# A change to a kernel

A Trainium2 kernel in raw Bass for eight cores. Each change is traced through the code before it is run; then its result is given, and at the end why.

## The inputs

The reference program's inputs, by name, type and shape, before any split over the cores:

~~~text
x: float32 [4, 512, 512]
ctx_1024: float32 [4, 512, 256]
L0_xattn_in_proj_w: float32 [512, 256]
L0_xattn_conv_w: float32 [512, 4]
L0_xattn_conv_b: float32 [512]
L0_xattn_x_proj_w: float32 [48, 512]
L0_xattn_dt_proj_w: float32 [512, 16]
L0_xattn_dt_proj_b: float32 [512]
L0_xattn_A_log: float32 [512, 16]
L0_xattn_D: float32 [512]
L0_ffn_lut: float32 [16]
L0_ffn_gate_idx: int32 [1376, 512]
L0_ffn_up_idx: int32 [1376, 512]
L0_ffn_down_idx: int32 [512, 1376]
~~~

## The kernel

This version passes the check below. Parts that the changes do not touch are left out, as marked.

~~~python
from contextlib import ExitStack
import concourse.bass as bass
import concourse.mybir as mybir
ALU = mybir.AluOpType
ACT = mybir.ActivationFunctionType
AX = mybir.AxisListType
F32 = mybir.dt.float32
F16 = mybir.dt.float16
I32 = mybir.dt.int32
I16 = mybir.dt.int16
P = 128
EPS = 1e-5
INTER = 1376
CORES = 8
def mamba_ffn(nc, ctx_t, x_gate, x_own, win_t, conv_w, conv_b, xproj_t, dt_t, dt_b, a_log, d_skip, lut_rep, shape_c,
              idx_gu, idx_dn, out):
    DM, L = ctx_t.shape
    DI = win_t.shape[1]
    DS = a_log.shape[1]
    DR = dt_t.shape[0]
    KC = conv_w.shape[1]
    NX = xproj_t.shape[1]
    TO, HID = x_own.shape
    ET, KM, TT, ST = DI // P, DM // P, TO // P, HID // P
    OWN = L - TO
    NLUT = 16
    NPAIR = NLUT // 2
    HALF = P // 2
    KG = HID // HALF
    JT = -(-INTER // P)
    NH = 2 * JT
    JD = 5
    NS = NH + JD
    TREE = JT - JD
    GRP = 2
    NGRP = DS // GRP
    DEC_RING = 3
    FAR, EVEN = 2, 6
    HSLOTS = 4
    YSLOTS = 3
    RING = 4
    ACT_LINES = (5, 3, 1, 6, 2, 4, 0)
    LINES = len(ACT_LINES)
    PLANES = NLUT // 2
    def rows(j):
        return min(P, INTER - j * P)
    def width(s):
        return KG * rows(s // 2) if s < NH else 2 * HID
    def gu_col(s):
        return sum(width(t) for t in range(s))
    def units(s):
        return [(c, min(512, width(s) - c)) for c in range(0, width(s), 512)]
    def unit_no(s):
        return sum(len(units(t)) for t in range(s))
    b_d = nc.dram_tensor("b_scratch", [DS, L], F32, kind="Internal").ap()
    ctx = ExitStack()
    with ctx:
        def sem(name):
            return ctx.enter_context(nc.semaphore(name))
        def sb(name, shape, dt=F32, stack=ctx):
            return stack.enter_context(nc.sbuf_tensor(name, shape, dt))
        bank = [ctx.enter_context(nc.psum_tensor(f"bank{i}", [P, 512], F32)) for i in range(8)]
        w_gu = sb("w_gu", [P, 2 * KG * INTER], F16)
        idx_d = sb("idx_d", [P, TREE, HID], I16)
        delta = sb("delta", [P, ET, L])
        du = sb("du", [P, ET, L])
        x1 = sb("x1", [P, TT, HID])
        gz = sb("gz", [P, TT, DI])
        acc_d = sb("acc_d", [P, TT, DI])
        z_t = sb("z_t", [P, TT, DI])
        ct = sb("ct", [P, TT, DS])
        neg_a = sb("neg_a", [P, ET, DS])
        cw = sb("cw", [P, ET, KC])
        vec = sb("vec", [P, 3, ET])
        halves = sb("halves", [P, 2 * ET + 1])
        cb_half, d_half, keep_half = halves[:, 0:ET], halves[:, ET:2 * ET], halves[:, 2 * ET:2 * ET + 1]
        consts = sb("consts", [P, 2 * P + 2])
        ident, stripe = consts[:, 0:P], consts[:, P:2 * P]
        below, keep = consts[:, 2 * P:2 * P + 1], consts[:, 2 * P + 1:2 * P + 2]
# ... lines 80 to 84 left out
        lut_parts = sb("lut_parts", [P, PLANES, 2])
        table = sb("table", [P, PLANES, P], F16)
# ... lines 87 to 97 left out
        zn = x1[:].rearrange("p a (b t) -> p (a b) t", t=TO)
        z_tanh = z_t[:].rearrange("p a (b t) -> p (a b) t", t=TO)
# ... lines 100 to 103 left out
            d_diag = sb("d_diag", [P, ET, P], stack=before)
            u_sb = sb("u_sb", [P, ET, L], stack=before)
            v_half = sb("v_half", [P, ET, L], stack=before)
            v_tanh = sb("v_tanh", [P, ET, L], stack=before)
# ... lines 108 to 110 left out
            xdbl = sb("xdbl", [NX, L], stack=before)
# ... lines 112 to 119 left out
            b_rows = sb("b_rows", [P, 2, GRP, L], stack=scanning)
# ... lines 121 to 139 left out
        names = """warm_ready cw_loaded cb_loaded vec_loaded consts_loaded lut_loaded xg_loaded proj_loaded
            x_loaded
            idxd_loaded half_ready halves_ready proj_half pad_zero setup_act diag_ready skip_diag lut_step table_ready xp_ready xpad_ready v_ready
            vh_ready u_ready xdbl_ready xdbl_copied dt_ready abs_ready relu_ready exp_ready w_ready t_ready ln_ready
            lnt_ready delta_ready du_ready ctt_ready ct_ready ud_ready ud_copied zstat zpow zn_ready ztanh_ready
            gz_ready gzt_ready gz_copied b_stored idx_cast planes_ready unit_ready unit_copied db_done dec_done scan_done
            ht_ready yp_ready y_even y_odd merged accd_done x1_ready fin_stat npow xn_ready xnt_ready xhi_ready
            xsub_ready xlo_ready negi_ready
            bit0_ready masks_ready pairs_act line_seven picked level wdhi_ready wdlo_ready gu_ready tanh_ready q_ready
            hs_ready hhi_ready hlo_ready dn_ready out_ready out_stored""".split()
        S = {name: sem(name) for name in names}
        idx_loaded = [sem(f"idx_loaded{i}") for i in range(2)]
        in_loaded = [sem(f"in_loaded{k}") for k in range(KM)]
        conv_step = [sem(f"conv_step{i}") for i in range(2)]
        b_loaded = [sem(f"b_loaded{i}") for i in range(2)]
        block = ctx.enter_context(nc.Block())
        DEC_BANK = (0, 1, 2)
        CONV_BANK = (7, 3, 4, 5)
        CONV_PE = 2
        XP_ORDER = (2, 0, 3, 1)
        U_ORDER = (2, 3, 0, 1)
        V_COUNT = {2: 1, 3: 2, 0: 4, 1: 6}
        WARM = 9
        GU_BANK = (7, 0, 1, 2)
        OUT_BANK = (3, 4)
        TURN_BANK = (3, 4)
        DECAY_BANK = (5, 6, 7)
        IN_SCAN = 2
        SCAN_STEPS = [min(NS, IN_SCAN + (n * (NS - IN_SCAN)) // (DS - 1)) for n in range(DS + 1)]
        assert SCAN_STEPS[DS] == NS
        GATES = ((), (0,), (1, 2), (3, 4), (5, 6), (7, 8), (9,), (10,))
        assert TREE == 6 and [j for g in GATES for j in g] == list(range(JT))
        def idx_count(s):
            return sum(16 if t < NH else 32 for t in range(s % 2, s + 1, 2))
        def decay_bank(n, et):
            return bank[DECAY_BANK[(n * ET + et) % DEC_RING]]
        @block.sync
        def _(sp):
            def load_idx(s):
                if s >= 2:
                    sp.wait_ge(S["idx_cast"], s - 1)
                if s < NH:
                    w = width(s)
                    sp.dma_start(idx_in[:, s % 2, 0:w], idx_gu[:, gu_col(s):gu_col(s) + w])\
                        .then_inc(idx_loaded[s % 2], 16)
                else:
                    j = s - NH
                    for side in range(2):
                        sp.dma_start(idx_in[side * HALF:(side + 1) * HALF, s % 2, :].rearrange("p (a h) -> p a h", a=2),
                                     idx_dn[:, j * HID:(j + 1) * HID].rearrange("(a p) h -> p a h", a=2))\
                            .then_inc(idx_loaded[s % 2], 16)
            for k in range(KM):
                sp.dma_start(ctx_sb[:, k, :], ctx_t[k * P:(k + 1) * P, :]).then_inc(in_loaded[k], 16)
                sp.dma_start(win_sb[:, k, :], win_t[k * P:(k + 1) * P, :]).then_inc(in_loaded[k], 16)
            sp.dma_start(xproj_sb[:], xproj_t.rearrange("(t p) k -> p t k", p=P)).then_inc(S["proj_loaded"], 16)
            sp.dma_start(dt_sb[:], dt_t).then_inc(S["proj_loaded"], 16)
            sp.wait_ge(in_loaded[KM - 1], 32)
            sp.dma_start(xg_sb[:], x_gate.rearrange("(s p) h -> p s h", p=P)).then_inc(S["xg_loaded"], 16)
            load_idx(0)
            load_idx(1)
            load_idx(2)
            sp.wait_ge(S["xdbl_copied"], 1)
            sp.dma_start(b_d, xdbl[DR:DR + DS, :]).then_inc(S["b_stored"], 16)
            sp.wait_ge(S["b_stored"], 16)
            sp.wait_ge(S["xp_ready"], ET)
            for g in range(NGRP):
                if g >= 2:
                    for s in range(SCAN_STEPS[(g - 2) * GRP], SCAN_STEPS[(g - 1) * GRP]):
                        if s + 2 < NS:
                            load_idx(s + 2)
                    sp.wait_ge(S["db_done"], (g - 1) * GRP)
                sp.dma_start(b_rows[:, g % 2], b_d[g * GRP:(g + 1) * GRP, :].partition_broadcast(P))\
                    .then_inc(b_loaded[g % 2], 16)
                if g == 1:
                    load_idx(3)
            for s in range(SCAN_STEPS[DS - 2 * GRP], NS - 2):
                load_idx(s + 2)
            sp.wait_ge(S["idx_cast"], NS)
            sp.dma_start(out_sb[:], x_own.rearrange("(c p) h -> p c h", p=P)).then_inc(S["x_loaded"], 16)
            for tt in range(TT):
                sp.wait_ge(S["out_ready"], tt + 1)
                sp.dma_start(out[tt * P:(tt + 1) * P, :], out_sb[:, tt, :]).then_inc(S["out_stored"], 16)
            sp.wait_ge(S["out_stored"], TT * 16)
        @block.gpsimd
        def _(pool):
            pool.memset(half[:], -0.5).then_inc(S["half_ready"], 1)
            for et in range(ET):
                pool.memset(xpad[:, et, 0:KC - 1], 0.0).then_inc(S["pad_zero"], 1)
            pool.wait_ge(S["consts_loaded"], 16)
            pool.tensor_scalar(keep_half, keep, 0.5, 1.0, ALU.mult, ALU.mult).then_inc(S["halves_ready"], 1)
            pool.wait_ge(S["cb_loaded"], 16)
            pool.tensor_scalar(cb_half, vec[:, 0, :], 0.5, 1.0, ALU.mult, ALU.mult).then_inc(S["halves_ready"], 1)
            pool.wait_ge(S["proj_loaded"], 32)
            pool.tensor_scalar(xproj_sb[:], xproj_sb[:], 0.5, 1.0, ALU.mult, ALU.mult).then_inc(S["proj_half"], 1)
            pool.wait_ge(S["vec_loaded"], 48)
            pool.tensor_scalar(d_half, vec[:, 2, :], 0.5, 1.0, ALU.mult, ALU.mult).then_inc(S["halves_ready"], 1)
            pool.tensor_scalar(neg_ident[:], ident, -1.0, 1.0, ALU.mult, ALU.mult).then_inc(S["negi_ready"], 1)
            pool.wait_ge(S["zstat"], ST + 3)
            pool.wait_ge(S["half_ready"], 1)
            pool.tensor_tensor(zsc[:, 2, :], zsc[:, 0, :], half[:], ALU.pow).then_inc(S["zpow"], 1)
            pool.wait_ge(S["zpow"], 1)
            pool.tensor_scalar(zsc[:, 3, :], zsc[:, 2, :], 0.5, 1.0, ALU.mult, ALU.mult).then_inc(S["zpow"], 1)
            pool.wait_ge(S["zpow"], 2)
            for st in range(ST):
                pool.tensor_scalar(zn[:, st, :], xg_sb[:, st, 0:TO], zsc[:, 1, st:st + 1], zsc[:, 3, st:st + 1],
                                   ALU.add, ALU.mult).then_inc(S["zn_ready"], 1)
            pool.dma_start(idx_d[:], idx_dn[:, JD * HID:].rearrange("p (j h) -> p j h", j=TREE)).then_inc(S["idxd_loaded"], 16)
            def state(n):
                g = n // GRP
                if n == 1:
                    pool.wait_ge(S["db_done"], 1)
                else:
                    pool.wait_ge(S["planes_ready"], PLANES * SCAN_STEPS[n - 1])
                if n % GRP == 0:
                    pool.wait_ge(b_loaded[g % 2], 16 * (g // 2 + 1))
                if n >= HSLOTS:
                    pool.wait_ge(S["ht_ready"], (n - HSLOTS + 1) * TT)
                pool.tensor_tensor(h[:, n % HSLOTS], du[:],
                                   b_rows[:, g % 2, n % GRP:n % GRP + 1, :].to_broadcast([P, ET, L]),
                                   ALU.mult).then_inc(S["db_done"], 1)
            def add(n):
                pool.wait_ge(S["yp_ready"], (n + 1) * TT)
                if n == 0:
                    pool.wait_ge(S["ud_copied"], TT)
                if n % 2 == 0:
                    if n >= 2:
                        pool.wait_ge(S["y_even"], 16 * (n // 2))
                    pool.dma_start(acc_d[:], y_part[:, n % YSLOTS], accum_op=ALU.add).then_inc(S["y_even"], 16)
                else:
                    if n >= 5:
                        pool.wait_ge(S["y_odd"], 16 * ((n - 3) // 2))
                    pool.dma_start(z_t[:], y_part[:, n % YSLOTS], accum_op=ALU.add).then_inc(S["y_odd"], 16)
            def merge():
                pool.wait_ge(S["yp_ready"], (DS - 1) * TT)
                pool.wait_ge(S["planes_ready"], PLANES * NS)
                pool.wait_ge(S["y_odd"], 16 * (DS // 2 - 2))
                pool.tensor_tensor(z_t[:], z_t[:], y_part[:, (DS - 2) % YSLOTS], ALU.add).then_inc(S["merged"], 1)
                pool.wait_ge(S["merged"], 1)
                pool.wait_ge(S["y_even"], 16 * (DS // 2 - 1))
                pool.tensor_tensor(acc_d[:], acc_d[:], z_t[:], ALU.add).then_inc(S["merged"], 1)
            for n in range(1, DS):
                if n == DS - 1:
                    add(n - 2)
                state(n)
# ... lines 284 to 291 left out
        def _(act):
            act.dma_start(cw[:], conv_w.rearrange("(t p) k -> p t k", p=P)).then_inc(S["cw_loaded"], 16)
            act.dma_start(consts[:], shape_c).then_inc(S["consts_loaded"], 16)
            act.dma_start(lut_in[:], lut_rep).then_inc(S["lut_loaded"], 16)
            act.preload_act_table_set("exp_and_others")
            with nc.allow_non_contiguous_dma(reason="512 numbers each"):
                act.dma_start(vec[:, 0, :], conv_b.rearrange("(t p) -> p t", p=P)).then_inc(S["cb_loaded"], 16)
                act.wait_ge(in_loaded[KM - 1], 32)
                act.dma_start(vec[:, 1, :], dt_b.rearrange("(t p) -> p t", p=P)).then_inc(S["vec_loaded"], 16)
                act.dma_start(vec[:, 2, :], d_skip.rearrange("(t p) -> p t", p=P)).then_inc(S["vec_loaded"], 16)
            act.dma_start(neg_a[:], a_log.rearrange("(t p) n -> p t n", p=P)).then_inc(S["vec_loaded"], 16)
            def copy_units(s):
                for i, (c, w) in enumerate(units(s)):
                    k = unit_no(s) + i
                    act.wait_ge(S["unit_ready"], k + 1)
                    if s < NH:
                        act.copy(w_gu[:, gu_col(s) + c:gu_col(s) + c + w], bank[DEC_BANK[k % 3]][:, 0:w])\
                            .then_inc(S["unit_copied"], 1)
                    else:
                        r = slice(i * HALF, (i + 1) * HALF)
                        act.copy(wd_hi[r, s - NH, :], bank[DEC_BANK[k % 3]][0:HALF, :])
                        act.copy(wd_lo[r, s - NH, :], bank[DEC_BANK[k % 3]][HALF:P, :]).then_inc(S["unit_copied"], 1)
            def cast(s):
                act.wait_ge(idx_loaded[s % 2], idx_count(s))
                if s >= 2:
                    act.wait_ge(S["planes_ready"], (s - 1) * PLANES)
                w = width(s)
                act.activation(idx_s[:, s % 2, 0:w], idx_in[:, s % 2, 0:w], ACT.Identity, bias=below)\
                    .then_inc(S["idx_cast"], 1)
            def decay(r):
                n, et = r // ET, r % ET
                if r >= DEC_RING:
                    act.wait_ge(S["scan_done"], r - DEC_RING + 1)
                if n == 0:
                    act.wait_ge(S["delta_ready"], et + 1)
                act.activation(decay_bank(n, et)[:], delta[:, et, :], ACT.Exp,
                               scale=neg_a[:, et, n:n + 1]).then_inc(S["dec_done"], 1)
            def weigh(n):
                m = n - YSLOTS
                if n == 0:
                    act.wait_ge(S["ct_ready"], 1)
                if n == 1:
                    act.wait_ge(S["gz_ready"], 1)
                    part = z_t
                else:
                    part = y_part[:, n % YSLOTS]
                if m >= 0 and m % 2 == 0:
                    act.wait_ge(S["y_even"], 16 * (m // 2 + 1))
                if m >= 3 and m % 2 == 1:
                    act.wait_ge(S["y_odd"], 16 * ((m - 1) // 2))
                for tt in range(TT):
                    act.wait_ge(S["ht_ready"], n * TT + tt + 1)
                    act.mul(part[:, tt, :], bank[TURN_BANK[tt]][:], ct[:, tt, n:n + 1]).then_inc(S["yp_ready"], 1)
            for i, et in enumerate(XP_ORDER):
                act.wait_ge(S["xp_ready"], i + 1)
                act.copy(xpad[:, et, KC - 1:], bank[3 + et][:]).then_inc(S["xpad_ready"], 1)
            act.wait_ge(S["consts_loaded"], 16)
            act.wait_ge(S["halves_ready"], 2)
            for i, et in enumerate(U_ORDER):
                if et < CONV_PE:
                    act.wait_ge(S["v_ready"], et + 1)
                    act.activation(delta[:, et, :], bank[CONV_BANK[et]][:], ACT.Identity, bias=vec[:, 0, et:et + 1])\
                        .then_inc(S["vh_ready"], 1)
                    act.activation(v_tanh[:, et, :], bank[CONV_BANK[et]][:], ACT.Tanh, scale=0.5,
                                   bias=cb_half[:, et:et + 1]).then_inc(S["vh_ready"], 1)
                else:
                    act.wait_ge(conv_step[et - CONV_PE], KC)
                    act.activation(v_tanh[:, et, :], delta[:, et, :], ACT.Tanh, scale=0.5).then_inc(S["vh_ready"], 1)
                if i == 1:
                    cast(0)
                    act.wait_ge(S["vec_loaded"], 48)
                    act.activation(neg_a[:], neg_a[:], ACT.Exp).then_inc(S["setup_act"], 1)
                    act.wait_ge(S["setup_act"], 1)
                    act.mul(neg_a[:], neg_a[:], -1.0).then_inc(S["setup_act"], 1)
            act.preload_act_table_set("natural_log_exp_and_others")
            act.wait_ge(S["halves_ready"], 3)
            for et in range(ET):
                act.mul(d_diag[:, et, :], ident, d_half[:, et:et + 1]).then_inc(S["skip_diag"], 1)
            act.wait_ge(S["xdbl_ready"], 1)
            act.copy(xdbl[:], bank[6][0:NX, :]).then_inc(S["xdbl_copied"], 1)
            cast(1)
            for et in range(ET):
                act.wait_ge(S["dt_ready"], et + 1)
                act.wait_ge(S["u_ready"], U_ORDER.index(et) + 1)
                act.activation(v_half[:, et, :], bank[CONV_BANK[et]][:], ACT.Abs, bias=vec[:, 1, et:et + 1])\
# ... lines 377 to 379 left out
                act.wait_ge(S["abs_ready"], et + 1)
                act.activation(v_half[:, et, :], v_half[:, et, :], ACT.Exp, scale=-1.0).then_inc(S["exp_ready"], 1)
                act.wait_ge(S["exp_ready"], et + 1)
                act.activation(du[:, et, :], v_half[:, et, :], ACT.Ln, bias=1.0).then_inc(S["ln_ready"], 1)
            act.wait_ge(S["ctt_ready"], 1)
            act.copy(ct[:], bank[6][:, 0:TT * NX].rearrange("p (t k) -> p t k", k=NX)[:, :, DR + DS:NX])\
                .then_inc(S["ct_ready"], 1)
            copy_units(0)
            cast(2)
            act.wait_ge(S["ct_ready"], 1)
            for r in range(DEC_RING):
                decay(r)
            for tt in range(TT):
                act.wait_ge(S["ud_ready"], tt + 1)
                act.copy(acc_d[:, tt, :], bank[TURN_BANK[tt]][:]).then_inc(S["ud_copied"], 1)
            copy_units(1)
            cast(3)
            act.preload_act_table_set("exp_and_others")
            for n in range(DS):
                for r in range(n * ET + DEC_RING, (n + 1) * ET):
                    decay(r)
                if n == 0:
                    act.wait_ge(S["zn_ready"], ST)
                    act.activation(z_tanh, zn, ACT.Tanh).then_inc(S["ztanh_ready"], 1)
                if n == 1:
                    for tt in range(TT):
                        act.wait_ge(S["gzt_ready"], tt + 1)
                        act.copy(gz[:, tt, :], bank[TURN_BANK[tt]][:]).then_inc(S["gz_copied"], 1)
                if n:
                    for s in range(SCAN_STEPS[n - 1], SCAN_STEPS[n]):
# ... lines 410 to 412 left out
                if n + 1 < DS:
                    for r in range((n + 1) * ET, (n + 1) * ET + DEC_RING):
                        decay(r)
                    weigh(n)
            def lines(j):
                act.wait_ge(S["bit0_ready"], j + 1)
                if j < 2:
                    act.wait_ge(S["ht_ready"], (DS - 2 + 2 * j) * TT)
                for k in ACT_LINES:
                    if j >= 2 and k == 6:
                        act.wait_ge(S["picked"], 2 * (j - 1))
                    if j >= 2 and k == 4:
                        act.wait_ge(S["level"], j - 1)
                    if j >= 2 and k == 0:
                        act.wait_ge(S["wdlo_ready"], j - 1)
                    act.activation(pair[:, j % 2, k, :], bit0[:, j % 2, :], ACT.Identity, scale=lut_d[:, k:k + 1],
                                   bias=lut_all[:, 2 * k:2 * k + 1]).then_inc(S["pairs_act"], 1)
            def high_down(j):
                act.wait_ge(S["level"], j + 1)
                if j == 0:
                    act.wait_ge(S["scan_done"], DS * ET)
                    act.wait_ge(S["merged"], 2)
                act.copy(wd_hi[:, JD + j, :], pair[:, j % 2, 0, :]).then_inc(S["wdhi_ready"], 1)
            def gate(j):
                r = rows(j)
                act.wait_ge(S["gu_ready"], j + 1)
                if j >= RING:
                    act.wait_ge(S["q_ready"], j - RING + 1)
                act.activation(g_tanh[0:r, j % RING, :], bank[GU_BANK[j % 4]][0:r, 0:TO], ACT.Tanh,
                               scale=tanh_scale[0:r, :]).then_inc(S["tanh_ready"], 1)
            def high_h(j):
                r = rows(j)
                act.wait_ge(S["hs_ready"], j + 1)
                act.copy(h_hi[0:r, j, :], q_gate[0:r, j % RING, :]).then_inc(S["hhi_ready"], 1)
# ... lines 447 to 472 left out
        def _(dve):
# ... lines 474 to 493 left out
            dve.tensor_scalar(lut_s[:], lut_in[:], lut_i[:, 1:2].bitcast(F32), 2.0 ** 10, ALU.mult, ALU.mult)\
                .then_inc(step, 1)
            dve.tensor_scalar(tanh_scale, lut_i[:, 0:1].bitcast(F32), 2.0 ** -19, None, ALU.mult).then_inc(step, 1)
            dve.tensor_scalar(sc[:, 4:5], lut_i[:, 0:1].bitcast(F32), lut_i[:, 0:1].bitcast(F32), None, ALU.mult)\
                .then_inc(step, 1)
            dve.wait_ge(step, 7)
            dve.tensor_scalar(out_scale, sc[:, 4:5], lut_i[:, 0:1].bitcast(F32), 2.0 ** -5, ALU.mult, ALU.mult)\
                .then_inc(step, 1)
            twos = lut_all.rearrange("p (j two) -> p j two", two=2)
            dve.tensor_tensor(lut_d[:], twos[:, :, 1], twos[:, :, 0], ALU.subtract).then_inc(step, 1)
            dve.tensor_copy(lut_hi16[:], lut_half).then_inc(step, 1)
            dve.wait_ge(step, 10)
            dve.tensor_copy(lut_parts[:, :, 0], lut_hi16[:]).then_inc(step, 1)
            dve.wait_ge(step, 11)
            dve.tensor_tensor(lut_parts[:, :, 1], lut_half, lut_parts[:, :, 0], ALU.subtract).then_inc(step, 1)
            def planes(s):
                w = width(s)
                dve.wait_ge(S["idx_cast"], s + 1)
                if s >= 2:
                    dve.wait_ge(S["unit_ready"], unit_no(s - 1))
                for q in range(PLANES):
                    dve.tensor_scalar(plane[:, s % 2, q, 0:w], idx_s[:, s % 2, 0:w], float(q), None,
                                      ALU.is_equal).then_inc(S["planes_ready"], 1)
            def take(i):
                et = U_ORDER[i]
                dve.wait_ge(S["vh_ready"], V_COUNT[et])
                dve.scalar_tensor_tensor(u_sb[:, et, :], v_tanh[:, et, :], 1.0, delta[:, et, :],
                                         ALU.add, ALU.mult).then_inc(S["u_ready"], 1)
            dve.wait_ge(S["pad_zero"], ET)
            dve.wait_ge(S["cb_loaded"], 16)
            for et in range(CONV_PE, ET):
                dve.wait_ge(S["xpad_ready"], XP_ORDER.index(et) + 1)
                dve.tensor_scalar(delta[:, et, :], xpad[:, et, 0:L], cw[:, et, 0:1], vec[:, 0, et:et + 1],
                                  ALU.mult, ALU.add).then_inc(conv_step[et - CONV_PE], 1)
                for k in range(1, KC):
                    dve.wait_ge(conv_step[et - CONV_PE], k)
                    dve.scalar_tensor_tensor(delta[:, et, :], xpad[:, et, k:k + L], cw[:, et, k:k + 1],
                                             delta[:, et, :], ALU.mult, ALU.add).then_inc(conv_step[et - CONV_PE], 1)
            take(0)
            take(1)
            dve.wait_ge(step, 12)
            dve.tensor_tensor(table[:].rearrange("p q (two c) -> p (q two) c", two=2),
                              stripe[:, 0:HALF].unsqueeze(1).broadcast_to([P, 2 * PLANES, HALF]),
                              lut_parts[:].rearrange("p q two -> p (q two)").unsqueeze(2)
                              .broadcast_to([P, 2 * PLANES, HALF]), ALU.mult).then_inc(S["table_ready"], 1)
            planes(0)
            take(2)
            take(3)
            dve.wait_ge(S["xg_loaded"], 16)
            for st in range(ST):
                dve.bn_stats(stats[:, st, :], xg_sb[:, st, :]).then_inc(S["zstat"], 1)
            dve.wait_ge(S["zstat"], ST)
            for st in range(ST):
                m = dve.bn_aggr(mv[:, st, :], stats[:, st, :])
            m.then_inc(S["zstat"], 1)
            dve.wait_ge(S["zstat"], ST + 1)
            dve.tensor_scalar(zsc[:, 0, :], mv[:, :, 1], EPS, None, ALU.add).then_inc(S["zstat"], 1)
            dve.tensor_scalar(zsc[:, 1, :], mv[:, :, 0], -1.0, None, ALU.mult).then_inc(S["zstat"], 1)
            planes(1)
            def rounding(et):
                dve.wait_ge(S["exp_ready"], et + 1)
                dve.tensor_scalar(v_tanh[:, et, :], v_half[:, et, :], 1.0, None, ALU.add).then_inc(S["w_ready"], 1)
                dve.wait_ge(S["w_ready"], et + 1)
                dve.scalar_tensor_tensor(v_tanh[:, et, :], v_tanh[:, et, :], 1.0, v_half[:, et, :],
                                         ALU.subtract, ALU.subtract).then_inc(S["t_ready"], 1)
            def finish_delta(et):
                dve.wait_ge(S["t_ready"], et + 1)
                dve.wait_ge(S["relu_ready"], et + 1)
                dve.tensor_tensor(delta[:, et, :], delta[:, et, :], v_tanh[:, et, :], ALU.subtract)\
                    .then_inc(S["lnt_ready"], 1)
                dve.wait_ge(S["ln_ready"], et + 1)
                dve.wait_ge(S["lnt_ready"], et + 1)
                dve.tensor_tensor(delta[:, et, :], delta[:, et, :], du[:, et, :], ALU.add)\
                    .then_inc(S["delta_ready"], 1)
            def delta_u(et):
                dve.wait_ge(S["delta_ready"], et + 1)
                dve.scalar_tensor_tensor(du[:, et, OWN:], delta[:, et, OWN:], 0.5, u_sb[:, et, OWN:],
                                         ALU.mult, ALU.mult).then_inc(S["du_ready"], 1)
                dve.scalar_tensor_tensor(du[:, et, 0:OWN], delta[:, et, 0:OWN], keep_half, u_sb[:, et, 0:OWN],
                                         ALU.mult, ALU.mult).then_inc(S["du_ready"], 1)
            dve.wait_ge(S["halves_ready"], 1)
            rounding(0)
            for et in range(ET):
                if et + 1 < ET:
                    rounding(et + 1)
                finish_delta(et)
                if et:
                    delta_u(et - 1)
            delta_u(ET - 1)
            dve.wait_ge(S["du_ready"], 2 * ET)
            dve.wait_ge(S["ud_ready"], TT)
            dve.wait_ge(b_loaded[0], 16)
            dve.tensor_tensor(h[:, 0], du[:], b_rows[:, 0, 0:1, :].to_broadcast([P, ET, L]), ALU.mult)\
                .then_inc(S["db_done"], 1)
            def scans(n):
                dve.wait_ge(S["db_done"], n + 1)
                for et in range(ET):
                    dve.wait_ge(S["dec_done"], n * ET + et + 1)
                    dve.tensor_tensor_scan(h[:, n % HSLOTS, et, :], decay_bank(n, et)[:],
                                           h[:, n % HSLOTS, et, :], 0.0, ALU.mult, ALU.add).then_inc(S["scan_done"], 1)
            def last_output(n):
                dve.wait_ge(S["merged"], 2)
                dve.wait_ge(S["ct_ready"], 1)
                for tt in range(TT):
                    dve.wait_ge(S["ht_ready"], n * TT + tt + 1)
                    dve.scalar_tensor_tensor(acc_d[:, tt, :], bank[TURN_BANK[tt]][:], ct[:, tt, n:n + 1],
                                             acc_d[:, tt, :], ALU.mult, ALU.add).then_inc(S["accd_done"], 1)
            for n in range(DS):
                scans(n)
                if n == 0:
                    dve.wait_ge(S["ztanh_ready"], 1)
                    dve.scalar_tensor_tensor(zn, z_tanh, 1.0, zn, ALU.add, ALU.mult).then_inc(S["gz_ready"], 1)
                for s in range(SCAN_STEPS[n], SCAN_STEPS[n + 1]):
                    planes(s)
            def lowest_bit(j):
                if j == 0:
                    dve.wait_ge(S["idxd_loaded"], 16)
                    dve.wait_ge(S["db_done"], DS)
                if j >= 2:
                    dve.wait_ge(S["pairs_act"], (j - 1) * LINES)
                dve.tensor_scalar(bit0[:, j % 2, :], idx_d[:, j, :], 1, None, ALU.bitwise_and)\
                    .then_inc(S["bit0_ready"], 1)
            def line_seven(j):
                dve.wait_ge(S["bit0_ready"], j + 1)
                if j < 2:
                    dve.wait_ge(S["ht_ready"], (DS - 2 + 2 * j) * TT)
                else:
                    dve.wait_ge(S["picked"], 2 * (j - 2) + 1)
                dve.tensor_scalar(pair[:, j % 2, NPAIR - 1, :], bit0[:, j % 2, :], lut_d[:, NPAIR - 1:NPAIR],
                                  lut_all[:, NLUT - 2:NLUT - 1], ALU.mult, ALU.add).then_inc(S["line_seven"], 1)
            def low_down(j):
                dve.wait_ge(S["wdhi_ready"], j + 1)
                dve.tensor_tensor(wd_lo[:, JD + j, :], pair[:, j % 2, 0, :], wd_hi[:, JD + j, :], ALU.subtract)\
                    .then_inc(S["wdlo_ready"], 1)
            def mask(j, i):
                if j >= 1:
                    if i < 2:
                        dve.wait_ge(S["picked"], 2 * (j - 1) + i + 1)
                    else:
                        dve.wait_ge(S["level"], j)
                dve.tensor_scalar(bits[:, i, :], idx_d[:, j, :], 2 << i, None, ALU.bitwise_and)\
                    .then_inc(S["masks_ready"], 1)
# ... lines 636 to 651 left out
            def gate(j):
                r = rows(j)
                dve.wait_ge(S["tanh_ready"], j + 1)
                if j >= RING:
                    dve.wait_ge(S["hlo_ready"], j - RING + 1)
                dve.scalar_tensor_tensor(q_gate[0:r, j % RING, :], g_tanh[0:r, j % RING, :], 1.0,
                                         bank[GU_BANK[j % 4]][0:r, 0:TO], ALU.add, ALU.mult).then_inc(S["q_ready"], 1)
                dve.wait_ge(S["q_ready"], j + 1)
                dve.scalar_tensor_tensor(q_gate[0:r, j % RING, :], bank[GU_BANK[j % 4]][0:r, TO:2 * TO], 2.0 ** -42,
                                         q_gate[0:r, j % RING, :], ALU.mult, ALU.mult).then_inc(S["hs_ready"], 1)
            def low_h(j):
                r = rows(j)
                dve.wait_ge(S["hhi_ready"], j + 1)
                dve.tensor_tensor(h_lo[0:r, j, :], q_gate[0:r, j % RING, :], h_hi[0:r, j, :], ALU.subtract)\
                    .then_inc(S["hlo_ready"], 1)
# ... lines 667 to 722 left out
        def _(pe):
# ... lines 724 to 759 left out
                m = pe.matmul(bank[6][0:NX, :], xproj_sb[:, et, :], u_sb[:, et, :],
                              start=(i == 0), stop=(i == ET - 1))
            m.then_inc(S["xdbl_ready"], 1)
            pe.wait_ge(S["xdbl_copied"], 1)
            for et in range(ET):
                if et < CONV_PE:
                    pe.wait_ge(S["vh_ready"], V_COUNT[et])
                pe.matmul(bank[CONV_BANK[et]][:], dt_sb[:, et * P:(et + 1) * P], xdbl[0:DR, :],
                          start=True, stop=True).then_inc(S["dt_ready"], 1)
            for tt in range(TT):
                m = pe.transpose(bank[6][:, tt * NX:(tt + 1) * NX], xdbl[:, OWN + tt * P:OWN + (tt + 1) * P],
                                 ident[0:NX, 0:NX])
            m.then_inc(S["ctt_ready"], 1)
            decode(0)
            pe.wait_ge(S["skip_diag"], ET)
            pe.wait_ge(S["u_ready"], ET)
            pe.wait_ge(S["relu_ready"], ET)
# ... lines 777 to 782 left out
            def turn_gate(tt):
                pe.wait_ge(S["gz_ready"], 1)
                pe.wait_ge(S["yp_ready"], tt + 1)
                for st in range(ST):
                    m = pe.transpose(bank[TURN_BANK[tt]][:, st * P:(st + 1) * P], zn[:, st, tt * P:(tt + 1) * P], ident)
                m.then_inc(S["gzt_ready"], 1)
            def turn(n):
                for tt in range(TT):
                    if n == 0:
                        pe.wait_ge(S["ud_copied"], tt + 1)
                    elif n == 1:
                        pe.wait_ge(S["gz_copied"], tt + 1)
                    else:
                        pe.wait_ge(S["yp_ready"], (n - 1) * TT + tt + 1)
                    for et in range(ET):
                        if tt == 0:
                            pe.wait_ge(S["scan_done"], n * ET + et + 1)
                        m = pe.transpose(bank[TURN_BANK[tt]][:, et * P:(et + 1) * P],
                                         h[:, n % HSLOTS, et, OWN + tt * P:OWN + (tt + 1) * P], ident)
                    m.then_inc(S["ht_ready"], 1)
            for n in range(DS):
                turn(n)
# ... lines 805 to 859 left out
def build(nc, shapes):
    args = [nc.dram_tensor(f"in_{k}", shape, dt, kind="ExternalInput").ap() for k, shape, dt in shapes]
    out = nc.dram_tensor("out_0", [256, 512], F32, kind="ExternalOutput").ap()
    mamba_ffn(nc, *args, out)
def kernel(x, ctx_1024, L0_xattn_in_proj_w, L0_xattn_conv_w, L0_xattn_conv_b, L0_xattn_x_proj_w,
# ... lines 865 to 870 left out
    def lay(a):
        return np.ascontiguousarray(np.asarray(a))
# ... lines 873 to 890 left out
    lut_rep = lay(np.concatenate([np.concatenate([np.tile(lut[:nl], (half, 1)), np.tile(lut[nl:], (half, 1))], axis=0),
                                  np.tile(lut, (part, 1))], axis=1))
# ... lines 893 to 906 left out
    for core in range(2 * nb):
# ... lines 908 to 920 left out
    for core in range(2 * nb):
# ... lines 922 to 925 left out
~~~

## The check

Each version is built for the chip and then run in the instruction-level simulator with its race detector on. The run must end, and the outputs must be finite and agree with the reference within bounds. A version can fail by a data race, a semaphore race, a deadlock, NaN or inf, wrong values, a read of memory that it has not written, or a refusal by the build. The simulator fills memory that was never written with NaN and refuses most reads of bytes that still belong to an earlier tile.

## Change 1, to the kernel above

~~~diff
--- before.py
+++ after.py
@@ -72,8 +72,8 @@
         neg_a = sb("neg_a", [P, ET, DS])
         cw = sb("cw", [P, ET, KC])
         vec = sb("vec", [P, 3, ET])
-        halves = sb("halves", [P, 2 * ET + 1])
-        cb_half, d_half, keep_half = halves[:, 0:ET], halves[:, ET:2 * ET], halves[:, 2 * ET:2 * ET + 1]
+        halves = sb("halves", [P, 2 * ET])
+        cb_half, d_half = halves[:, 0:ET], halves[:, ET:2 * ET]
         consts = sb("consts", [P, 2 * P + 2])
         ident, stripe = consts[:, 0:P], consts[:, P:2 * P]
         below, keep = consts[:, 2 * P:2 * P + 1], consts[:, 2 * P + 1:2 * P + 2]
@@ -141,7 +141,7 @@
             x_loaded
             idxd_loaded half_ready halves_ready proj_half pad_zero setup_act diag_ready skip_diag lut_step table_ready xp_ready xpad_ready v_ready
             vh_ready u_ready xdbl_ready xdbl_copied dt_ready abs_ready relu_ready exp_ready w_ready t_ready ln_ready
-            lnt_ready delta_ready du_ready ctt_ready ct_ready ud_ready ud_copied zstat zpow zn_ready ztanh_ready
+            lnt_ready delta_ready du_ready first_ready ctt_ready ct_ready ud_ready ud_copied zstat zpow zn_ready ztanh_ready
             gz_ready gzt_ready gz_copied b_stored idx_cast planes_ready unit_ready unit_copied db_done dec_done scan_done
             ht_ready yp_ready y_even y_odd merged accd_done x1_ready fin_stat npow xn_ready xnt_ready xhi_ready
             xsub_ready xlo_ready negi_ready
@@ -194,11 +194,11 @@
             sp.dma_start(xproj_sb[:], xproj_t.rearrange("(t p) k -> p t k", p=P)).then_inc(S["proj_loaded"], 16)
             sp.dma_start(dt_sb[:], dt_t).then_inc(S["proj_loaded"], 16)
             sp.wait_ge(in_loaded[KM - 1], 32)
+            load_idx(0)
             sp.dma_start(xg_sb[:], x_gate.rearrange("(s p) h -> p s h", p=P)).then_inc(S["xg_loaded"], 16)
-            load_idx(0)
             load_idx(1)
             load_idx(2)
-            sp.wait_ge(S["xdbl_copied"], 1)
+            sp.wait_ge(S["xdbl_copied"], 2)
             sp.dma_start(b_d, xdbl[DR:DR + DS, :]).then_inc(S["b_stored"], 16)
             sp.wait_ge(S["b_stored"], 16)
             sp.wait_ge(S["xp_ready"], ET)
@@ -207,7 +207,7 @@
                     for s in range(SCAN_STEPS[(g - 2) * GRP], SCAN_STEPS[(g - 1) * GRP]):
                         if s + 2 < NS:
                             load_idx(s + 2)
-                    sp.wait_ge(S["db_done"], (g - 1) * GRP)
+                    sp.wait_ge(S["db_done"], (g - 1) * GRP - 1)
                 sp.dma_start(b_rows[:, g % 2], b_d[g * GRP:(g + 1) * GRP, :].partition_broadcast(P))\
                     .then_inc(b_loaded[g % 2], 16)
                 if g == 1:
@@ -225,14 +225,17 @@
             pool.memset(half[:], -0.5).then_inc(S["half_ready"], 1)
             for et in range(ET):
                 pool.memset(xpad[:, et, 0:KC - 1], 0.0).then_inc(S["pad_zero"], 1)
-            pool.wait_ge(S["consts_loaded"], 16)
-            pool.tensor_scalar(keep_half, keep, 0.5, 1.0, ALU.mult, ALU.mult).then_inc(S["halves_ready"], 1)
             pool.wait_ge(S["cb_loaded"], 16)
             pool.tensor_scalar(cb_half, vec[:, 0, :], 0.5, 1.0, ALU.mult, ALU.mult).then_inc(S["halves_ready"], 1)
             pool.wait_ge(S["proj_loaded"], 32)
             pool.tensor_scalar(xproj_sb[:], xproj_sb[:], 0.5, 1.0, ALU.mult, ALU.mult).then_inc(S["proj_half"], 1)
             pool.wait_ge(S["vec_loaded"], 48)
             pool.tensor_scalar(d_half, vec[:, 2, :], 0.5, 1.0, ALU.mult, ALU.mult).then_inc(S["halves_ready"], 1)
+            pool.wait_ge(S["consts_loaded"], 16)
+            pool.wait_ge(S["halves_ready"], 2)
+            for et in range(ET):
+                pool.tensor_scalar(d_diag[:, et, :], ident, d_half[:, et:et + 1], 1.0, ALU.mult, ALU.mult)\
+                    .then_inc(S["skip_diag"], 1)
             pool.tensor_scalar(neg_ident[:], ident, -1.0, 1.0, ALU.mult, ALU.mult).then_inc(S["negi_ready"], 1)
             pool.wait_ge(S["zstat"], ST + 3)
             pool.wait_ge(S["half_ready"], 1)
@@ -246,9 +249,7 @@
             pool.dma_start(idx_d[:], idx_dn[:, JD * HID:].rearrange("p (j h) -> p j h", j=TREE)).then_inc(S["idxd_loaded"], 16)
             def state(n):
                 g = n // GRP
-                if n == 1:
-                    pool.wait_ge(S["db_done"], 1)
-                else:
+                if n >= 2:
                     pool.wait_ge(S["planes_ready"], PLANES * SCAN_STEPS[n - 1])
                 if n % GRP == 0:
                     pool.wait_ge(b_loaded[g % 2], 16 * (g // 2 + 1))
@@ -277,6 +278,12 @@
                 pool.wait_ge(S["merged"], 1)
                 pool.wait_ge(S["y_even"], 16 * (DS // 2 - 1))
                 pool.tensor_tensor(acc_d[:], acc_d[:], z_t[:], ALU.add).then_inc(S["merged"], 1)
+            pool.wait_ge(b_loaded[0], 16)
+            for et in range(ET):
+                pool.wait_ge(S["du_ready"], et + 1)
+                pool.tensor_tensor(h[:, 0, et, :], du[:, et, :], b_rows[:, 0, 0, :], ALU.mult)\
+                    .then_inc(S["first_ready"], 1)
+            pool.wait_ge(S["first_ready"], ET)
             for n in range(1, DS):
                 if n == DS - 1:
                     add(n - 2)
@@ -296,7 +303,7 @@
             act.preload_act_table_set("exp_and_others")
             with nc.allow_non_contiguous_dma(reason="512 numbers each"):
                 act.dma_start(vec[:, 0, :], conv_b.rearrange("(t p) -> p t", p=P)).then_inc(S["cb_loaded"], 16)
-                act.wait_ge(in_loaded[KM - 1], 32)
+                act.wait_ge(in_loaded[0], 32)
                 act.dma_start(vec[:, 1, :], dt_b.rearrange("(t p) -> p t", p=P)).then_inc(S["vec_loaded"], 16)
                 act.dma_start(vec[:, 2, :], d_skip.rearrange("(t p) -> p t", p=P)).then_inc(S["vec_loaded"], 16)
             act.dma_start(neg_a[:], a_log.rearrange("(t p) n -> p t n", p=P)).then_inc(S["vec_loaded"], 16)
@@ -346,7 +353,7 @@
                 act.wait_ge(S["xp_ready"], i + 1)
                 act.copy(xpad[:, et, KC - 1:], bank[3 + et][:]).then_inc(S["xpad_ready"], 1)
             act.wait_ge(S["consts_loaded"], 16)
-            act.wait_ge(S["halves_ready"], 2)
+            act.wait_ge(S["halves_ready"], 1)
             for i, et in enumerate(U_ORDER):
                 if et < CONV_PE:
                     act.wait_ge(S["v_ready"], et + 1)
@@ -357,18 +364,17 @@
                 else:
                     act.wait_ge(conv_step[et - CONV_PE], KC)
                     act.activation(v_tanh[:, et, :], delta[:, et, :], ACT.Tanh, scale=0.5).then_inc(S["vh_ready"], 1)
+                if i == 0:
+                    cast(0)
                 if i == 1:
-                    cast(0)
                     act.wait_ge(S["vec_loaded"], 48)
                     act.activation(neg_a[:], neg_a[:], ACT.Exp).then_inc(S["setup_act"], 1)
                     act.wait_ge(S["setup_act"], 1)
                     act.mul(neg_a[:], neg_a[:], -1.0).then_inc(S["setup_act"], 1)
             act.preload_act_table_set("natural_log_exp_and_others")
-            act.wait_ge(S["halves_ready"], 3)
-            for et in range(ET):
-                act.mul(d_diag[:, et, :], ident, d_half[:, et:et + 1]).then_inc(S["skip_diag"], 1)
             act.wait_ge(S["xdbl_ready"], 1)
-            act.copy(xdbl[:], bank[6][0:NX, :]).then_inc(S["xdbl_copied"], 1)
+            act.mul(xdbl[:, 0:OWN], bank[6][0:NX, 0:OWN], keep[0:NX, :]).then_inc(S["xdbl_copied"], 1)
+            act.copy(xdbl[:, OWN:], bank[6][0:NX, OWN:]).then_inc(S["xdbl_copied"], 1)
             cast(1)
             for et in range(ET):
                 act.wait_ge(S["dt_ready"], et + 1)
@@ -380,27 +386,25 @@
                 act.wait_ge(S["abs_ready"], et + 1)
                 act.activation(v_half[:, et, :], v_half[:, et, :], ACT.Exp, scale=-1.0).then_inc(S["exp_ready"], 1)
                 act.wait_ge(S["exp_ready"], et + 1)
+                act.activation(v_tanh[:, et, :], v_half[:, et, :], ACT.Identity, bias=1.0).then_inc(S["w_ready"], 1)
                 act.activation(du[:, et, :], v_half[:, et, :], ACT.Ln, bias=1.0).then_inc(S["ln_ready"], 1)
             act.wait_ge(S["ctt_ready"], 1)
             act.copy(ct[:], bank[6][:, 0:TT * NX].rearrange("p (t k) -> p t k", k=NX)[:, :, DR + DS:NX])\
                 .then_inc(S["ct_ready"], 1)
-            copy_units(0)
-            cast(2)
             act.wait_ge(S["ct_ready"], 1)
             for r in range(DEC_RING):
                 decay(r)
-            for tt in range(TT):
-                act.wait_ge(S["ud_ready"], tt + 1)
-                act.copy(acc_d[:, tt, :], bank[TURN_BANK[tt]][:]).then_inc(S["ud_copied"], 1)
-            copy_units(1)
-            cast(3)
-            act.preload_act_table_set("exp_and_others")
+            copy_units(0)
+            cast(2)
             for n in range(DS):
                 for r in range(n * ET + DEC_RING, (n + 1) * ET):
                     decay(r)
                 if n == 0:
-                    act.wait_ge(S["zn_ready"], ST)
-                    act.activation(z_tanh, zn, ACT.Tanh).then_inc(S["ztanh_ready"], 1)
+                    for tt in range(TT):
+                        act.wait_ge(S["ud_ready"], tt + 1)
+                        act.copy(acc_d[:, tt, :], bank[TURN_BANK[tt]][:]).then_inc(S["ud_copied"], 1)
+                    copy_units(1)
+                    cast(3)
                 if n == 1:
                     for tt in range(TT):
                         act.wait_ge(S["gzt_ready"], tt + 1)
@@ -413,6 +417,10 @@
                 if n + 1 < DS:
                     for r in range((n + 1) * ET, (n + 1) * ET + DEC_RING):
                         decay(r)
+                    if n == 0:
+                        act.preload_act_table_set("exp_and_others")
+                        act.wait_ge(S["zn_ready"], ST)
+                        act.activation(z_tanh, zn, ACT.Tanh).then_inc(S["ztanh_ready"], 1)
                     weigh(n)
             def lines(j):
                 act.wait_ge(S["bit0_ready"], j + 1)
@@ -506,12 +514,17 @@
             dve.tensor_copy(lut_parts[:, :, 0], lut_hi16[:]).then_inc(step, 1)
             dve.wait_ge(step, 11)
             dve.tensor_tensor(lut_parts[:, :, 1], lut_half, lut_parts[:, :, 0], ALU.subtract).then_inc(step, 1)
-            def planes(s):
+            dve.wait_ge(step, 12)
+            dve.tensor_tensor(table[:].rearrange("p q (two c) -> p (q two) c", two=2),
+                              stripe[:, 0:HALF].unsqueeze(1).broadcast_to([P, 2 * PLANES, HALF]),
+                              lut_parts[:].rearrange("p q two -> p (q two)").unsqueeze(2)
+                              .broadcast_to([P, 2 * PLANES, HALF]), ALU.mult).then_inc(S["table_ready"], 1)
+            def planes(s, first=0, last=PLANES):
                 w = width(s)
                 dve.wait_ge(S["idx_cast"], s + 1)
                 if s >= 2:
                     dve.wait_ge(S["unit_ready"], unit_no(s - 1))
-                for q in range(PLANES):
+                for q in range(first, last):
                     dve.tensor_scalar(plane[:, s % 2, q, 0:w], idx_s[:, s % 2, 0:w], float(q), None,
                                       ALU.is_equal).then_inc(S["planes_ready"], 1)
             def take(i):
@@ -531,14 +544,10 @@
                                              delta[:, et, :], ALU.mult, ALU.add).then_inc(conv_step[et - CONV_PE], 1)
             take(0)
             take(1)
-            dve.wait_ge(step, 12)
-            dve.tensor_tensor(table[:].rearrange("p q (two c) -> p (q two) c", two=2),
-                              stripe[:, 0:HALF].unsqueeze(1).broadcast_to([P, 2 * PLANES, HALF]),
-                              lut_parts[:].rearrange("p q two -> p (q two)").unsqueeze(2)
-                              .broadcast_to([P, 2 * PLANES, HALF]), ALU.mult).then_inc(S["table_ready"], 1)
-            planes(0)
             take(2)
+            planes(0, 0, 3)
             take(3)
+            planes(0, 3)
             dve.wait_ge(S["xg_loaded"], 16)
             for st in range(ST):
                 dve.bn_stats(stats[:, st, :], xg_sb[:, st, :]).then_inc(S["zstat"], 1)
@@ -551,8 +560,6 @@
             dve.tensor_scalar(zsc[:, 1, :], mv[:, :, 0], -1.0, None, ALU.mult).then_inc(S["zstat"], 1)
             planes(1)
             def rounding(et):
-                dve.wait_ge(S["exp_ready"], et + 1)
-                dve.tensor_scalar(v_tanh[:, et, :], v_half[:, et, :], 1.0, None, ALU.add).then_inc(S["w_ready"], 1)
                 dve.wait_ge(S["w_ready"], et + 1)
                 dve.scalar_tensor_tensor(v_tanh[:, et, :], v_tanh[:, et, :], 1.0, v_half[:, et, :],
                                          ALU.subtract, ALU.subtract).then_inc(S["t_ready"], 1)
@@ -567,11 +574,8 @@
                     .then_inc(S["delta_ready"], 1)
             def delta_u(et):
                 dve.wait_ge(S["delta_ready"], et + 1)
-                dve.scalar_tensor_tensor(du[:, et, OWN:], delta[:, et, OWN:], 0.5, u_sb[:, et, OWN:],
+                dve.scalar_tensor_tensor(du[:, et, :], delta[:, et, :], 0.5, u_sb[:, et, :],
                                          ALU.mult, ALU.mult).then_inc(S["du_ready"], 1)
-                dve.scalar_tensor_tensor(du[:, et, 0:OWN], delta[:, et, 0:OWN], keep_half, u_sb[:, et, 0:OWN],
-                                         ALU.mult, ALU.mult).then_inc(S["du_ready"], 1)
-            dve.wait_ge(S["halves_ready"], 1)
             rounding(0)
             for et in range(ET):
                 if et + 1 < ET:
@@ -580,14 +584,13 @@
                 if et:
                     delta_u(et - 1)
             delta_u(ET - 1)
-            dve.wait_ge(S["du_ready"], 2 * ET)
             dve.wait_ge(S["ud_ready"], TT)
-            dve.wait_ge(b_loaded[0], 16)
-            dve.tensor_tensor(h[:, 0], du[:], b_rows[:, 0, 0:1, :].to_broadcast([P, ET, L]), ALU.mult)\
-                .then_inc(S["db_done"], 1)
             def scans(n):
-                dve.wait_ge(S["db_done"], n + 1)
+                if n:
+                    dve.wait_ge(S["db_done"], n)
                 for et in range(ET):
+                    if n == 0:
+                        dve.wait_ge(S["first_ready"], et + 1)
                     dve.wait_ge(S["dec_done"], n * ET + et + 1)
                     dve.tensor_tensor_scan(h[:, n % HSLOTS, et, :], decay_bank(n, et)[:],
                                            h[:, n % HSLOTS, et, :], 0.0, ALU.mult, ALU.add).then_inc(S["scan_done"], 1)
@@ -600,15 +603,15 @@
                                              acc_d[:, tt, :], ALU.mult, ALU.add).then_inc(S["accd_done"], 1)
             for n in range(DS):
                 scans(n)
+                for s in range(SCAN_STEPS[n], SCAN_STEPS[n + 1]):
+                    planes(s)
                 if n == 0:
                     dve.wait_ge(S["ztanh_ready"], 1)
                     dve.scalar_tensor_tensor(zn, z_tanh, 1.0, zn, ALU.add, ALU.mult).then_inc(S["gz_ready"], 1)
-                for s in range(SCAN_STEPS[n], SCAN_STEPS[n + 1]):
-                    planes(s)
             def lowest_bit(j):
                 if j == 0:
                     dve.wait_ge(S["idxd_loaded"], 16)
-                    dve.wait_ge(S["db_done"], DS)
+                    dve.wait_ge(S["db_done"], DS - 1)
                 if j >= 2:
                     dve.wait_ge(S["pairs_act"], (j - 1) * LINES)
                 dve.tensor_scalar(bit0[:, j % 2, :], idx_d[:, j, :], 1, None, ALU.bitwise_and)\
@@ -760,7 +763,7 @@
                 m = pe.matmul(bank[6][0:NX, :], xproj_sb[:, et, :], u_sb[:, et, :],
                               start=(i == 0), stop=(i == ET - 1))
             m.then_inc(S["xdbl_ready"], 1)
-            pe.wait_ge(S["xdbl_copied"], 1)
+            pe.wait_ge(S["xdbl_copied"], 2)
             for et in range(ET):
                 if et < CONV_PE:
                     pe.wait_ge(S["vh_ready"], V_COUNT[et])
~~~

### Trace

1. The diff in order.
 - `keep_half` leaves `halves`; semaphore `first_ready` is new.
 - SP: `load_idx(0)` moves before the `xg_sb` load. `xdbl_copied` is awaited at 2. The `b_rows` reload waits for `db_done` one lower.
 - Pool: `d_diag` is built here with `skip_diag`. `state(1)` loses its wait. `h[:, 0]` is now made here, slice by slice, with `first_ready`.
 - ACT: the `vec_loaded` loads are gated by `in_loaded[0]`, and `halves_ready` is awaited at 1. `cast(0)` comes earlier, `xdbl` is written in two parts, and the w step comes here. Decays, `ud` copies and `Tanh` are reordered.
 - DVE: `table` moves up and `planes(0)` is split. `du_ready` counts once per `et`. The first product is gone, and planes come before `gz`.
 - PE: `xdbl_copied` is awaited at 2.

2. `halves_ready`: Pool raises it to 1 with `cb_half` and to 2 with `d_half`. ACT waits for 1 and reads `cb_half`. Pool waits for 2 before reading `d_half`. `consts_loaded` covers `ident`. `skip_diag` still reaches 4. All operands are SBUF, so Pool may use them. The counts agree.

3. `xdbl`: columns 0:OWN are multiplied by `keep[0:NX, :]`, the rest copied. ACT waited for `consts_loaded` earlier, and ACT may read bank 6. With `keep` 0, the B rows are 0 there, so every product `du*B` is 0 and h stays 0 whatever delta is. With `keep` 1 nothing changes. A 0/1 `keep` gives the old values; its host line is left out. SP and PE both wait for 2, so neither sees half a tensor.

4. `table` now precedes `take(0)`, whose `vh_ready` wait had implied `consts_loaded`. Does DVE still know that `stripe` is loaded? The conv diagonals under `diag_ready` are not made by the printed Pool or ACT code. That leaves the omitted DVE head, which would need `ident` from the same load. The wait itself is not printed, so this stays a small doubt.

5. The w step: ACT writes `v_tanh[:, et]` after `exp_ready`. `take` had read it, and ACT waited for `u_ready` at `U_ORDER.index(et) + 1`. DVE reads it after `w_ready` et+1. ACT's affine is one fused step with one rounding, by the Trainium skill's ScalarE page, so `x + 1` rounds as before. `v_half` is only read by both engines at that point. No fault.

6. `db_done`: state n now brings it to n.
 - g=2 waits for 1: state 1 is done, and state 0 was awaited by Pool through `first_ready` 4.
 - g=3 waits for 3, and g=7 waits for 11, the last state of group 5.
 - `scans(1)` waits for 1, `scans(15)` for 15, and `lowest_bit` for 15, the new total.
 
 These match.

7. Can the new ACT order lock? NS is 27, and `SCAN_STEPS` starts 2, 3, 5.
 - `decay(0..2)` need delta only. `copy_units(0)` takes units 0 and 1.
 - `decay(3)` waits for `scan_done` 1. That needs `ud_ready` 2 and `first_ready` 1, neither of which needs the later `ud_copied`.
 - `ud_copied` releases turn(0), and `copy_units(1)` follows.
 - `decay(6)` waits for `scan_done` 4. `Tanh` then releases `gz`. DVE's `planes(2)` needs `idx_cast` 3 and `unit_ready` 2, both earlier.
 
 No cycle shows in the printed part; PE's decode calls are partly left out.

8. Banks: decays 0, 1, 2 write banks 5, 6, 7. Bank 6 was read by the `ct` copy, awaited by `ct_ready`. Banks 5 and 7 were last written by the dt matmuls, awaited by `dt_ready`. PE's decode uses 0, 1, 2 and the skip product 3, 4. No shared bank.

9. Next, who owns the bytes of `h` when Pool first writes them? The old code wrote `h[:, 0]` on DVE after `du_ready` 2·ET and `dve.wait_ge(S["ud_ready"], TT)`. Pool's `state(1)` stood behind `db_done` 1, so it too was behind `ud_ready`. Now Pool waits only for `b_loaded[0]` and `du_ready` et+1.

10. Does `h` lie over tensors of `before`? Its allocation line is left out, but printed waits locate it.
 - `line_seven` and `lines` guard `pair` slot 0 by `ht_ready` at 14·TT and slot 1 by 16·TT. That fits h slots 0, 1 (states 12, 13) and 2, 3 (states 14, 15) exactly.
 - `bit0` waits for the last `db_done`, which fits `b_rows`. So `h`, then `b_rows`, sit in a region reused later.
 - `b_rows` is in `scanning`. SP fills it after `xdbl_copied` and `xp_ready` 4, so it lies over things finished by the xp matmuls and cannot lie over `u_sb`, `v_half` or `v_tanh`, still in use then.
 - `d_diag` is 2048 bytes and the other three 8192 each with L=512: 26624 bytes, allocated one after another in `before`. `h` is 4·4·512·4 = 32768 bytes.
 
 If both stacks start at one address, with `d_diag` first, `h` covers all four, and `b_rows` follows over later tensors. This explains why the old first product needed `ud_ready`.

11. With that layout, `h[:, 0, 0]` is bytes 0 to 2047, which is `d_diag`. `h[:, 0, 1]` is `u_sb[:, 0]`, and so on up to `u_sb[:, 2]`. DVE's own read of `u_sb[:, et-1]` is complete when `du_ready` reaches et+1. PE's skip product reads `d_diag` and `u_sb` after `skip_diag`, `u_ready` and `relu_ready` 4, behind `decode(0)`. It announces completion by `ud_ready`. Does `du_ready` 1 imply it? `delta_u(0)` needs `finish_delta(1)` at most, and no DVE line before it waits for `ud_ready`. `b_loaded[0]` descends from `xdbl_copied`, also earlier. Pool waits for nothing from PE there.

12. DVE's kept `ud_ready` wait stands before the scans, after Pool may already have written. `state(1)` too can write slot 1 over the tail of `u_sb[:, 3]` before PE has read it. The engines are ordered only by semaphores, so Pool's write and PE's read have no order.

13. Weighing: counts, values and the wait graph hold as printed. The strongest finding is the lost `ud_ready` edge between PE's skip product and Pool's first writes into `h`. It rests on the layout deduced in step 10, since the allocation itself is left out. The `stripe` doubt in step 4 ranks far below. The forecast is a data race in SBUF.

Verdict before the run: it fails with a data race (chance of passing: 24 in 100).

### Result

The version failed with a data race.

~~~text
RaceCondition: Single-core race (core 0)
WRITE(h) without proper synchronization with prior op READ(u_sb) which is PE instruction #55, but this WRITE is only synchronized with PE instructions through #32.
Prior Instruction I-1772 :  PE Matmult out=[dt.float32@bank3_set+384:[[512, 128], [1, 128]]] in=[dt.float32@d_diag_set+384:[[512, 128], [1, 128]], dt.float32@u_sb_set+1792:[[2048, 128], [1, 128]]] start_tensor_calc=True stop_tensor_calc=True tile_size=(128, 128) tile_position=(0, 0)  update:S[ud_ready]++1
Current Instruction I-175 :  PL TensorTensor wait:S[du_ready]>=1 out=[dt.float32@h_set:[[8192, 128], [1, 512]]] in=[dt.float32@du_set:[[2048, 128], [1, 512]], dt.float32@b_rows_set:[[2048, 128], [1, 512]]] op=AluOpType.mult  update:S[first_ready]++1
~~~

## Trying a fix

Steps 9 to 12 found it: Pool's `h` write waits for `du_ready` 1, not `ud_ready`. The message's `u_sb` offset 1792 is slice 3, unlike step 11's layout. `delta_u(3)` also reads that slice, so a repair must supply `ud_ready` TT and `du_ready` ET before slice 0.

~~~diff
--- before.py
+++ after.py
@@ -280,6 +280,7 @@
                 pool.tensor_tensor(acc_d[:], acc_d[:], z_t[:], ALU.add).then_inc(S["merged"], 1)
             pool.wait_ge(b_loaded[0], 16)
+            pool.wait_ge(S["du_ready"], ET)
+            pool.wait_ge(S["ud_ready"], TT)
             for et in range(ET):
-                pool.wait_ge(S["du_ready"], et + 1)
                 pool.tensor_tensor(h[:, 0, et, :], du[:, et, :], b_rows[:, 0, 0, :], ALU.mult)\
                     .then_inc(S["first_ready"], 1)
~~~

Pool's first write now follows PE's skip product and the last `delta_u`, which itself follows the last use of `v_half` and `v_tanh`. `state(1)` stands behind the same waits. Neither semaphore needs a later Pool instruction, so no cycle appears in the printed code, and the four slice products still raise `first_ready` one by one. The remaining risk is a second fault in the reordered `ACT` stream or the omitted PE lines. Chance of passing: 87 in 100.

The patched version passed the check.

The run confirms that the two waits in front of Pool's first write remove the reported race and that no further fault shows in the simulator; the patched version was not run on a chip. It cures the fault, but gives up the overlap of Pool's products with the remaining `delta_u` calls. "a repair must supply" holds only while slice 0 keeps those bytes. That `delta_u(3)` conflicts too follows from the message: its read of slice 3 contains the named one. No run tried `ud_ready` TT with the per-slice waits for `du_ready` et+1 kept, so the run does not show that `du_ready` ET is needed.

## Why change 1 failed

The rule comes from the message: a write needs a semaphore path from the completion of another engine's earlier read of the same bytes. Before the change, DVE's waits for `du_ready` 2·ET and `ud_ready` TT stood before the first product, and `db_done` 1 held `state(1)` behind it. The Trainium skill's overview calls unsynchronised access to the same memory a real hazard; a chip could feed the skip product overwritten values (not run).

The trace in hindsight. Steps 9 and 11 decided it: `du_ready` 1 carries no `ud_ready`. The layout was a guess. Step 11's "`h[:, 0, 0]` is bytes 0 to 2047, which is `d_diag`" does not fit: that layout puts the named read at bytes 9216 to 9727 of `h`, outside the write. Step 10's "`h` covers all four" and step 11's mapping of the later slices onto `u_sb[:, 0]` to `u_sb[:, 2]` fall with it, if ranges are compared by byte. Step 12's "write slot 1 over the tail of `u_sb[:, 3]`" likely falls too: slot 1 starts 8192 bytes into `h`, beyond `u_sb`. The trace also missed that slice 0 likely raced DVE's own later read of `u_sb[:, 3]`; in the patched version `du_ready` ET orders the two. The step 4 doubt about `stripe` is settled for the simulator, as the patched version keeps that order and passed.

To carry over. When a first write into reused SBUF moves to another engine, list the waits that stood before it on the old engine, the old engine's own earlier reads included, and check that the new engine's waits imply each one covering the former tenant's readers.
